# A change to a kernel

A Trainium2 kernel in raw Bass. Each change is traced through the code before it is run; then its result is given, and at the end why.

## The inputs

The reference program's inputs, by name, type and shape:

~~~text
r_dense_features: float32 [2048, 128]
ids: int32 [2048, 26]
tbl_0: float32 [1250, 128]
tbl_1: float32 [1250, 128]
tbl_2: float32 [1000, 128]
tbl_3: float32 [125000, 128]
tbl_4: float32 [12500, 128]
tbl_5: float32 [1000, 128]
tbl_6: float32 [1250, 128]
tbl_7: float32 [1250, 128]
tbl_8: float32 [12500, 128]
tbl_9: float32 [1250, 128]
tbl_10: float32 [1000, 128]
tbl_11: float32 [1250, 128]
tbl_12: float32 [1000, 128]
tbl_13: float32 [1000, 128]
tbl_14: float32 [1000, 128]
tbl_15: float32 [1000, 128]
tbl_16: float32 [1250, 128]
tbl_17: float32 [1250, 128]
tbl_18: float32 [12500, 128]
tbl_19: float32 [1000, 128]
tbl_20: float32 [1250, 128]
tbl_21: float32 [12500, 128]
tbl_22: float32 [1250, 128]
tbl_23: float32 [1000, 128]
tbl_24: float32 [12500, 128]
tbl_25: float32 [1000, 128]
W_top1: float32 [607, 512]
b_top1: float32 [512]
W_top2: float32 [512, 256]
b_top2: float32 [256]
W_top3: float32 [256, 1]
~~~

## The kernel

This version passes the check below.

~~~python
from contextlib import ExitStack
import concourse.bass as bass
from concourse import mybir
F32 = mybir.dt.float32
F32R = mybir.dt.float32r
I32 = mybir.dt.int32
U32 = mybir.dt.uint32
ALU = mybir.AluOpType
ACT = mybir.ActivationFunctionType
P = 128
LOOKUP_TABLES = [2, 5, 10, 12, 13, 14, 15, 19]
ROWS = 37
GROUP = 6
FIRST = -41.0
PER_GATHER = 1.34
def build(nc, aps, out):
    ids = aps["ids"]
    B, NTAB = ids.shape
    D = aps["r_dense_features"].shape[1]
    assert D == P
    F = NTAB + 1
    NA = F - 1
    H1 = aps["W_top1"].shape[1]
    H2 = aps["W_top2"].shape[1]
    PAIRS = F * (F - 1) // 2
    TILE = P
    T = 4
    RS = T * TILE
    HALF = RS // 2
    NB = B // RS
    NTILE = B // TILE
    NL = len(LOOKUP_TABLES)
    GATHER_TABLES = [f for f in range(NTAB) if f not in LOOKUP_TABLES]
    NG = len(GATHER_TABLES)
    VP = 125
    KT = aps[f"tbl_{LOOKUP_TABLES[0]}"].shape[0] // VP
    assert all(aps[f"tbl_{f}"].shape[0] == VP * KT for f in LOOKUP_TABLES)
    VP16 = VP // 16 * 16
    CH = 2
    KC = KT // CH
    QUAD = 4
    QW = 32
    NI = HALF // QUAD
    GROUPS_STEP = 8
    STEPS = NI // GROUPS_STEP
    TSTEPS = STEPS // 2
    PER_BANK = 4
    K_PAIR = [(k, min(P, PAIRS - k)) for k in range(0, PAIRS, P)]
    KX = len(K_PAIR)
    NU = 4
    COUPLES_OF = [range(NA // 2 * b // NU, NA // 2 * (b + 1) // NU) for b in range(NU)]
    assert max(len(c) for c in COUPLES_OF) <= 4
    PAIR0 = [F * a - a * (a + 1) // 2 for a in range(F)]
    XGROUPS = [list(range(g, min(g + 4, NG + 1))) for g in range(0, NG + 1, 4)]
    NX = len(XGROUPS)
    RING = 3
    WARM_UP = 16
    assert (NL, NX, TSTEPS, H1 // P, H2 // P) == (8, 5, 4, 4, 2)
    def stages():
        def rows(r, t, *groups):
            for g in groups:
                yield "rows", r, t, g
        def layer(stage, r, h, *blocks):
            for n in blocks:
                yield stage, r, h, n
        for r in range(NB):
            first, last = r == 0, r == NB - 1
            q = r - 1
            for m in range(NL):
                yield "lookup", r, m, 0
                if not first:
                    if m in (0, 1):
                        yield from layer("layer2", q, 0, m)
                    if m == 2:
                        yield from layer("layer3", q, 0, 0)
                    if m in (2, 3):
                        yield from layer("unblock", q, 1, 2 * m - 4, 2 * m - 3)
                    if m == 4:
                        yield from layer("pairs", q, 1, 0, 1, 2)
                    if m in (5, 6):
                        yield from layer("layer1", q, 1, m - 5)
                if m in (5, 6):
                    yield from rows(r, 0, m - 5)
            yield from rows(r, 0, 2)
            if not first:
                yield from layer("layer1", q, 1, 2)
            yield from rows(r, 0, 3, 4)
            if not first:
                yield from layer("layer1", q, 1, 3)
            yield from rows(r, 1, 0)
            for s in range(TSTEPS):
                yield "products", r, 0, s
                yield from rows(r, 1, s + 1)
            if not first:
                yield from layer("layer2", q, 1, 0)
            for s in range(TSTEPS):
                yield "products", r, 1, s
                yield from rows(r, 2, s)
            yield from rows(r, 2, 4)
            if not first:
                yield from layer("layer2", q, 1, 1)
            for s in range(TSTEPS):
                yield "products", r, 2, s
                yield from rows(r, 3, s)
                yield from layer("unblock", r, 0, s)
            yield from rows(r, 3, 4)
            if not first:
                yield from layer("layer3", q, 1, 0)
            for s in range(TSTEPS):
                yield "products", r, 3, s
                if s == 0:
                    yield from layer("pairs", r, 0, 0, 1, 2)
                else:
                    yield from layer("layer1", r, 0, s - 1)
            yield from layer("layer1", r, 0, 3)
            if last:
                yield from layer("unblock", r, 1, 0)
                yield from layer("layer2", r, 0, 0)
                yield from layer("unblock", r, 1, 1, 2)
                yield from layer("layer2", r, 0, 1)
                yield from layer("unblock", r, 1, 3)
                yield from layer("layer3", r, 0, 0)
                yield from layer("pairs", r, 1, 0, 1, 2)
                yield from layer("layer1", r, 1, 0, 1, 2, 3)
                yield from layer("layer2", r, 1, 0, 1)
                yield from layer("layer3", r, 1, 0)
    RING_STAGES = ("rows", "lookup", "unblock", "pairs", "layer1", "layer2", "layer3")
    WORK = {"rows": 0.44, "lookup": 4.1, "unblock": 0.4, "pairs": 0.25, "layer1": 1.75, "layer2": 1.75, "layer3": 0.9,
            "products": 1.8}
    USE = {}
    DONE = []
    done = 12.0
    for stage in stages():
        done += WORK[stage[0]]
        if stage[0] in RING_STAGES:
            USE[stage] = len(USE)
            DONE.append(done)
    def filled(*stage):
        return USE[stage] + 1
    def emptied(*stage):
        return USE[stage] % RING, USE[stage] // RING + 1
    def filled_by(work):
        return sum(d <= work for d in DONE)
    def on_vector(r, h, b):
        return b % 2 == 1 and (h == 0 or r == NB - 1)
    with ExitStack() as ctx:
        def sb(name, shape, dt=F32):
            return ctx.enter_context(nc.sbuf_tensor(name, shape, dt))
        def sem(name):
            return ctx.enter_context(nc.semaphore(name))
        ident = sb("ident", [P, P])
        ids_all = sb("ids_all", [P, NTILE, NTAB], I32)
        ids_round = sb("ids_round", [NTAB, RS], F32R)
        pick = sb("pick", [NTAB, NTAB], F32R)
        vrow_i = sb("vrow_i", [VP, KT], I32)
        vrow = sb("vrow", [VP, KT])
        table_hi = sb("table_hi", [VP, NL, KT, D], F32R)
        table_lo = sb("table_lo", [VP, NL, KT, D], F32R)
        onehot = sb("onehot", [VP, CH, KC, RS], F32R)
        rows = sb("rows", [P, ROWS, D])
        dense = sb("dense", [P, 2, D])
        XT = sb("xt", [D, RS, QW])
        A = sb("A", [P, 2, NA, NI])
        pairs_and_more = sb("pairs_and_more", [NI + NTAB, QUAD, PAIRS])
        x_dense = sb("x_dense", [P, 2, HALF])
        x = sb("x", [P, KX, HALF])
        h1 = sb("h1", [P, H1 // P, HALF])
        w1 = sb("w1", [P, 1 + KX, H1])
        w2 = sb("w2", [P, H1 // P, H2])
        w3 = sb("w3", [P, H2 // P])
        b1 = sb("b1", [P, H1 // P])
        b2 = sb("b2", [P, H2 // P])
        h2 = x[:, 0:H2 // P, :]
        early_a = A[:].rearrange("p h a g -> p (h a g)")
        pairs = pairs_and_more[0:NI]
        beside_pairs = pairs_and_more[NI:].rearrange("p j x -> p (j x)")
        ids_round_i = beside_pairs[:, 0:RS].bitcast(I32)
        y_row = beside_pairs[0:1, RS:RS + HALF]
        W = KT * D
        h1_flat, w1_flat, w2_flat = (t[:].rearrange("p k s -> p (k s)") for t in (h1, w1, w2))
        raw_places = [h1_flat[:, 0:W], early_a[:, 0:W], early_a[:, W:2 * W], early_a[:, 2 * W:3 * W], w1_flat[:, 0:W],
                      w1_flat[:, W:2 * W], w2_flat[:, 0:W]]
        NRAW = len(raw_places)
        raw = [raw_places[m % NRAW][0:VP].rearrange("p (k d) -> p k d", k=KT) for m in range(NL)]
        w1_again = w2_flat[:, 0:H1]
        ring = ctx.enter_context(nc.psum_tensor("ring", [P, RING, 512], F32))
        idb = ctx.enter_context(nc.psum_tensor("idb", [P, RS], F32))
        gram = ctx.enter_context(nc.psum_tensor("gram", [P, 2, 2, 512], F32))
        ids_landed = sem("ids_landed")
        ids_round_landed = sem("ids_round_landed")
        ids_round_ready = sem("ids_round_ready")
        pick_ready = sem("pick_ready")
        idb_ready = sem("idb_ready")
        rows_landed = [[sem(f"rows_landed{q}_{u}") for u in range(NG // GROUP)] for q in range(3)]
        dense_landed = [sem(f"dense_landed{q}") for q in range(2)]
        raw_landed = [sem(f"raw_landed{m}") for m in range(NL)]
        w1_landed = sem("w1_landed")
        weights_landed = sem("weights_landed")
        const_ready = sem("const_ready")
        vrow_ready = sem("vrow_ready")
        pads_cleared = sem("pads_cleared")
        hi_ready = sem("hi_ready")
        lo_ready = sem("lo_ready")
        w1_ready = sem("w1_ready")
        onehot_ready = sem("onehot_ready")
        first_chunk_used = sem("first_chunk_used")
        ring_filled = sem("ring_filled")
        ring_emptied = [sem(f"ring_emptied{q}") for q in range(RING)]
        gram_ready = sem("gram_ready")
        gram_act = sem("gram_act")
        gram_dve = sem("gram_dve")
        y_stored = sem("y_stored")
        block = ctx.enter_context(nc.Block())
        def xt_features(t):
            return XT[:, t * TILE:(t + 1) * TILE, :].rearrange("d s f -> d f s")
        def product_views(t, s, j):
            g0 = (t % 2 * TSTEPS + s) * GROUPS_STEP
            dst = A[QW * j:QW * (j + 1), t // 2, :, g0:g0 + GROUPS_STEP].rearrange("b a (u g) -> b u g a", g=PER_BANK)
            src = gram[QW * j:QW * (j + 1), s % 2, :, 0:PER_BANK * QUAD * NA].rearrange(
                "b u (g x) -> b u g x", g=PER_BANK)[:, :, :, NA * j:NA * (j + 1)]
            return dst, src
        def unblocked_views(b, ps):
            for i, u in enumerate(COUPLES_OF[b]):
                for a, p0 in ((2 * u, 0), (2 * u + 1, NI)):
                    blk = ps[p0:p0 + NI, i * P:(i + 1) * P].rearrange("p (j b) -> p j b", j=QUAD)
                    yield pairs[:, :, PAIR0[a]:PAIR0[a] + NA - a], blk[:, :, a + 1:F]
        def step_index(r, t, s):
            return (r * T + t) * TSTEPS + s
        @block.sync
        def _(sp):
            def load_ids_round(r):
                if r:
                    sp.wait_ge(ids_round_ready, r)
                sp.dma_start(ids_round_i, aps["ids_t"][:, r * RS:(r + 1) * RS]).then_inc(ids_round_landed, 16)
            def load_raw(m):
                if m >= NRAW:
                    sp.wait_ge(lo_ready, m - NRAW + 1)
                src = aps[f"tbl_{LOOKUP_TABLES[m]}"].rearrange("(p k) d -> p k d", k=KT)
                for part in (slice(0, VP16), slice(VP16, VP)):
                    sp.dma_start(raw[m][part], src[part]).then_inc(raw_landed[m], 16)
            def load_dense(k):
                if k >= 2:
                    sp.wait_ge(ring_filled, filled("rows", (k - 2) // T, (k - 2) % T, 0))
                sp.dma_start(dense[:, k % 2], aps["r_dense_features"][k * TILE:(k + 1) * TILE, :]).then_inc(
                    dense_landed[k % 2], 16)
            sp.dma_start(ids_all[:], ids.rearrange("(t p) f -> p t f", p=P)).then_inc(ids_landed, 16)
            load_ids_round(0)
            for m in range(NL):
                load_raw(m)
                if m == 3:
                    load_dense(0)
            load_dense(1)
            load_ids_round(1)
            W1, W2 = aps["W_top1"], aps["W_top2"]
            sp.wait_ge(lo_ready, NL)
            sp.dma_start(w1[:, 0], W1[0:D, :]).then_inc(w1_landed, 16)
            sp.dma_start(w1_again, W1[D + PAIRS:2 * D + PAIRS, :]).then_inc(w1_landed, 16)
            for k, (k0, w) in enumerate(K_PAIR):
                sp.dma_start(w1[0:w, 1 + k], W1[D + k0:D + k0 + w, :]).then_inc(weights_landed, 16)
            with nc.allow_non_contiguous_dma(reason="biases and W3: a few hundred single values, once"):
                sp.dma_start(w3[:], aps["W_top3"].rearrange("(k p) o -> p (k o)", p=P)).then_inc(weights_landed, 16)
                sp.dma_start(b1[:], aps["b_top1"].rearrange("(n p) -> p n", p=P)).then_inc(weights_landed, 16)
                sp.dma_start(b2[:], aps["b_top2"].rearrange("(n p) -> p n", p=P)).then_inc(weights_landed, 16)
            sp.wait_ge(w1_ready, 1)
            sp.dma_start(w2[:], W2.rearrange("(k p) n -> p k n", p=P)).then_inc(weights_landed, 16)
            for k in range(2, NTILE):
                load_dense(k)
                if k % T == 2 and 1 < k // T + 1 < NB:
                    load_ids_round(k // T + 1)
        @block.gpsimd
        def _(pool):
            def lower_part(m):
                pool.wait_ge(hi_ready, m + 1)
                pool.tensor_tensor(table_lo[:, m], raw[m], table_hi[:, m].bitcast(F32), ALU.subtract).then_inc(lo_ready, 1)
            def gathers(k):
                for g, f in enumerate(GATHER_TABLES):
                    i = k * NG + g
                    if i >= ROWS and (g == 0 or group_of(i - ROWS) != group_of(i - ROWS - 1)):
                        pool.wait_ge(ring_filled, filled("rows", *group_of(i - ROWS)))
                    if i % GROUP == 0 and progress_for(i, k) > 0:
                        pool.wait_ge(ring_filled, progress_for(i, k))
                    pool.indirect_dma_start(
                        rows[:, i % ROWS, :], None, aps[f"tbl_{f}"],
                        bass.IndirectOffsetOnAxis(ap=ids_all[:, k, f:f + 1].bitcast(U32), axis=0),
                    ).then_inc(rows_landed[k % 3][g // GROUP], 16)
                    if i % 2 == 1 and i // 2 < NL:
                        lower_part(i // 2)
            def progress_for(i, k):
                if k == 0:
                    return 0
                return min(filled_by(FIRST + PER_GATHER * i), USE["rows", (k - 1) // T, (k - 1) % T, 0])
            def group_of(i):
                k, g = divmod(i, NG)
                return k // T, k % T, (1 + g) // 4
            pool.iota(vrow_i[:], pattern=[[1, KT]], base=0, channel_multiplier=KT).then_inc(const_ready, 1)
            pool.memset(ident[:], 0.0).then_inc(const_ready, 1)
            pool.wait_ge(const_ready, 2)
            pool.affine_select(out=ident[:], in_=ident[:], compare_op=ALU.not_equal, fill=1.0, base=0,
                               pattern=[[-1, P]], channel_multiplier=1).then_inc(const_ready, 1)
            pool.wait_ge(ids_landed, 16)
            for k in range(NTILE):
                gathers(k)
        @block.tensor
        def _(pe):
            def claim(*stage):
                n = USE[stage]
                if n >= RING:
                    pe.wait_ge(ring_emptied[n % RING], n // RING)
                return ring[:, n % RING, :]
            def wait_emptied(*stage):
                place, count = emptied(*stage)
                pe.wait_ge(ring_emptied[place], count)
            def spread_ids(r, m):
                u = r * NL + m
                if m == 0:
                    pe.wait_ge(ids_round_ready, r + 1)
                if u:
                    pe.wait_ge(onehot_ready, CH * u)
                f = LOOKUP_TABLES[m]
                pe.matmul(idb[:], pick[:, f:f + 1].to_broadcast([NTAB, P]), ids_round[:], start=True,
                          stop=True).then_inc(idb_ready, 1)
            def lookup(r, m):
                ps = claim("lookup", r, m, 0)
                u = r * NL + m
                if r == 0:
                    pe.wait_ge(lo_ready, m + 1)
                for c in range(CH):
                    pe.wait_ge(onehot_ready, CH * u + c + 1)
                    for k in range(KC):
                        for part in (table_hi, table_lo):
                            last = pe.matmul(ps, part[:, m, c * KC + k, :], onehot[:, c, k, :],
                                             start=(c == 0 and k == 0 and part is table_hi),
                                             stop=(c == CH - 1 and k == KC - 1 and part is table_lo))
                        if c == CH - 1 and k == 0 and m + 1 < NL:
                            spread_ids(r, m + 1)
                    last.then_inc(first_chunk_used if c == 0 else ring_filled, 1)
            def gathered_first_for(g):
                groups_of = [{(row - 1) // GROUP for row in bank if row} for bank in XGROUPS]
                return sorted(groups_of[g] - set().union(*groups_of[:g]))
            def transpose_rows(r, t, g):
                k = r * T + t
                if g == 0:
                    pe.wait_ge(dense_landed[k % 2], 16 * (k // 2 + 1))
                for u in gathered_first_for(g):
                    pe.wait_ge(rows_landed[k % 3][u], 16 * GROUP * (k // 3 + 1))
                ps = claim("rows", r, t, g)
                for i, row in enumerate(XGROUPS[g]):
                    src = rows[:, (k * NG + row - 1) % ROWS, :] if row else dense[:, k % 2, :]
                    last = pe.transpose(ps[:, i * P:(i + 1) * P], src, ident[:])
                last.then_inc(ring_filled, 1)
            def products(r, t, s):
                n = step_index(r, t, s)
                if s == 0:
                    wait_emptied("rows", r, t, NX - 1)
                if n >= 2:
                    pe.wait_ge(gram_act, n - 1)
                    pe.wait_ge(gram_dve, n - 1)
                for g in range(GROUPS_STEP):
                    col = (g % PER_BANK) * QUAD * NA
                    s0 = t * TILE + (s * GROUPS_STEP + g) * QUAD
                    four = XT[:, s0:s0 + QUAD, :].rearrange("d j f -> d (j f)")
                    last = pe.matmul(gram[:, s % 2, g // PER_BANK, col:col + QUAD * NA], four, XT[:, s0:s0 + QUAD, 0:NA],
                                     start=True, stop=True)
                last.then_inc(gram_ready, 1)
            def unblock(r, h, b):
                if b == 0:
                    n = step_index(r, 2 * h + 1, TSTEPS - 1) + 1
                    pe.wait_ge(gram_act, n)
                    pe.wait_ge(gram_dve, n)
                ps = claim("unblock", r, h, b)
                for i, u in enumerate(COUPLES_OF[b]):
                    couple = A[:, h, 2 * u:2 * u + 2, :].rearrange("p a g -> p (a g)")
                    last = pe.transpose(ps[:, i * P:(i + 1) * P], couple, ident[:])
                last.then_inc(ring_filled, 1)
            def transpose_pairs(r, h, k):
                if k == 0:
                    wait_emptied("unblock", r, h, NU - 2)
                    wait_emptied("unblock", r, h, NU - 1)
                k0, w = K_PAIR[k]
                ps = claim("pairs", r, h, k)
                for j in range(QUAD):
                    last = pe.transpose(ps[0:w, j * NI:(j + 1) * NI], pairs[:, j, k0:k0 + w], ident[0:NI, 0:NI])
                last.then_inc(ring_filled, 1)
            def layer1(r, h, n):
                if n == 0:
                    if r + h == 0:
                        pe.wait_ge(w1_ready, 1)
                        pe.wait_ge(weights_landed, 16 * N_WEIGHTS)
                    wait_emptied("pairs", r, h, len(K_PAIR) - 1)
                ps = claim("layer1", r, h, n)[:, 0:HALF]
                pe.matmul(ps, w1[:, 0, n * P:(n + 1) * P], x_dense[:, h, :], start=True, stop=False)
                for k, (k0, w) in enumerate(K_PAIR):
                    last = pe.matmul(ps, w1[0:w, 1 + k, n * P:(n + 1) * P], x[0:w, k, :], start=False, stop=(k == KX - 1))
                last.then_inc(ring_filled, 1)
            def layer2(r, h, n):
                if n == 0:
                    wait_emptied("layer1", r, h, H1 // P - 1)
                ps = claim("layer2", r, h, n)
                for k in range(H1 // P):
                    last = pe.matmul(ps[:, 0:HALF], w2[:, k, n * P:(n + 1) * P], h1[:, k, :], start=(k == 0),
                                     stop=(k == H1 // P - 1))
                last.then_inc(ring_filled, 1)
            def layer3(r, h):
                wait_emptied("layer2", r, h, H2 // P - 1)
                ps = claim("layer3", r, h, 0)
                for k in range(H2 // P):
                    last = pe.matmul(ps[0:1, 0:HALF], w3[:, k:k + 1], h2[:, k, :], start=(k == 0),
                                     stop=(k == H2 // P - 1))
                last.then_inc(ring_filled, 1)
            pe.wait_ge(const_ready, 3)
            for _ in range(WARM_UP):
                pe.transpose(gram[:, 0, 0, 0:P], ident[:], ident[:])
            pe.wait_ge(pads_cleared, 1)
            pe.wait_ge(pick_ready, 1)
            spread_ids(0, 0)
            for stage, r, a, n in stages():
                if stage == "products" and a == 2 and n == 0 and r + 1 < NB:
                    spread_ids(r + 1, 0)
                if stage == "lookup":
                    lookup(r, a)
                elif stage == "rows":
                    transpose_rows(r, a, n)
                elif stage == "products":
                    products(r, a, n)
                elif stage == "unblock":
                    unblock(r, a, n)
                elif stage == "pairs":
                    transpose_pairs(r, a, n)
                elif stage == "layer1":
                    layer1(r, a, n)
                elif stage == "layer2":
                    layer2(r, a, n)
                elif stage == "layer3":
                    layer3(r, a)
        @block.scalar
        def _(act):
            def bank(*stage):
                act.wait_ge(ring_filled, filled(*stage))
                return ring[:, USE[stage] % RING, :]
            def upper_part(m):
                act.wait_ge(raw_landed[m], 32)
                act.copy(table_hi[:, m], raw[m]).then_inc(hi_ready, 1)
            def store_lookup(r, m):
                ps = bank("lookup", r, m, 0)
                act.copy(XT[:, :, 1 + NG + m], ps).then_inc(ring_emptied[emptied("lookup", r, m, 0)[0]], 1)
            def store_rows(r, t, g):
                ps = bank("rows", r, t, g)
                f0, n = XGROUPS[g][0], len(XGROUPS[g])
                if g == 0:
                    half = x_dense[:, t // 2].rearrange("d (j i) -> d j i", j=QUAD)
                    act.copy(half[:, :, t % 2 * (NI // 2):(t % 2 + 1) * (NI // 2)],
                             ps[:, 0:P].rearrange("d (i j) -> d j i", j=QUAD))
                act.copy(xt_features(t)[:, f0:f0 + n], ps[:, 0:n * P].rearrange("d (f s) -> d f s", f=n)).then_inc(
                    ring_emptied[emptied("rows", r, t, g)[0]], 1)
            def store_products(r, t, s):
                act.wait_ge(gram_ready, step_index(r, t, s) + 1)
                act.copy(*product_views(t, s, 3)).then_inc(gram_act, 1)
            def store_unblocked(r, h, b):
                ps = bank("unblock", r, h, b)
                for dst, src in unblocked_views(b, ps):
                    last = act.copy(dst, src)
                last.then_inc(ring_emptied[emptied("unblock", r, h, b)[0]], 1)
            def store_pairs(r, h, k):
                w = K_PAIR[k][1]
                ps = bank("pairs", r, h, k)
                act.copy(x[0:w, k, :], ps[0:w, 0:HALF]).then_inc(ring_emptied[emptied("pairs", r, h, k)[0]], 1)
            def store_layer(stage, r, h, n, h_next, bias):
                ps = bank(stage, r, h, n)
                act.activation(h_next[:, n, :], ps[:, 0:HALF], ACT.Relu, bias=bias[:, n:n + 1]).then_inc(
                    ring_emptied[emptied(stage, r, h, n)[0]], 1)
            def store_y(r, h):
                n = 2 * r + h
                ps = bank("layer3", r, h, 0)
                if n:
                    act.wait_ge(y_stored, 16 * n)
                act.copy(y_row.rearrange("o (i j) -> o j i", j=QUAD),
                         ps[0:1, 0:HALF].rearrange("o (j i) -> o j i", j=QUAD)).then_inc(
                    ring_emptied[emptied("layer3", r, h, 0)[0]], 1)
                place, count = emptied("layer3", r, h, 0)
                act.wait_ge(ring_emptied[place], count)
                first = r * RS + h * HALF
                act.dma_start(out[first:first + HALF, :].rearrange("s o -> o s"), y_row).then_inc(y_stored, 16)
            act.wait_ge(const_ready, 3)
            act.copy(x[:, 0, 0:P], ident[:])
            act.wait_ge(pads_cleared, 1)
            upper_part(0)
            upper_part(1)
            for stage, r, a, n in stages():
                if stage == "lookup":
                    if r == 0 and a + 2 < NL:
                        upper_part(a + 2)
                    store_lookup(r, a)
                elif stage == "rows":
                    store_rows(r, a, n)
                elif stage == "products":
                    store_products(r, a, n)
                elif stage == "unblock" and not on_vector(r, a, n):
                    store_unblocked(r, a, n)
                elif stage == "pairs":
                    store_pairs(r, a, n)
                elif stage == "layer1":
                    store_layer(stage, r, a, n, h1, b1)
                elif stage == "layer2":
                    store_layer(stage, r, a, n, h2, b2)
                elif stage == "layer3":
                    store_y(r, a)
            act.wait_ge(y_stored, 16 * 2 * NB)
        @block.vector
        def _(dve):
            def one_hot(r, m, chunks=range(CH)):
                u = r * NL + m
                dve.wait_ge(idb_ready, u + 1)
                for c in chunks:
                    if u:
                        if c == 0:
                            dve.wait_ge(first_chunk_used, u)
                        else:
                            dve.wait_ge(ring_filled, filled("lookup", (u - 1) // NL, (u - 1) % NL, 0))
                    dve.tensor_tensor(onehot[:, c], idb[0:VP].unsqueeze(1).to_broadcast([VP, KC, RS]),
                                      vrow[:, c * KC:(c + 1) * KC].unsqueeze(2).to_broadcast([VP, KC, RS]),
                                      ALU.is_equal).then_inc(onehot_ready, 1)
            def ids_of_round(r):
                dve.wait_ge(ids_round_landed, 16 * (r + 1))
                if r:
                    dve.wait_ge(idb_ready, NL * r)
                dve.tensor_copy(ids_round[:], ids_round_i).then_inc(ids_round_ready, 1)
            def store_products(r, t, s):
                dve.wait_ge(gram_ready, step_index(r, t, s) + 1)
                dve.tensor_copy(*product_views(t, s, 0))
                dve.tensor_copy(*product_views(t, s, 1))
                dve.tensor_copy(*product_views(t, s, 2)).then_inc(gram_dve, 1)
            def store_unblocked(r, h, b):
                dve.wait_ge(ring_filled, filled("unblock", r, h, b))
                place, _ = emptied("unblock", r, h, b)
                for dst, src in unblocked_views(b, ring[:, place, :]):
                    last = dve.tensor_copy(dst, src)
                last.then_inc(ring_emptied[place], 1)
            dve.memset(XT[:, :, F:QW], 0.0).then_inc(pads_cleared, 1)
            dve.wait_ge(const_ready, 1)
            dve.tensor_copy(vrow[:], vrow_i[:]).then_inc(vrow_ready, 1)
            dve.wait_ge(const_ready, 3)
            dve.tensor_copy(pick[:], ident[0:NTAB, 0:NTAB]).then_inc(pick_ready, 1)
            ids_of_round(0)
            dve.wait_ge(vrow_ready, 1)
            one_hot(0, 0)
            for stage, r, a, n in stages():
                if stage == "lookup" and a + 1 < NL:
                    one_hot(r, a + 1)
                elif stage == "lookup" and r == 0:
                    dve.wait_ge(w1_landed, 32)
                    dve.tensor_tensor(w1[:, 0], w1[:, 0], w1_again, ALU.add).then_inc(w1_ready, 1)
                    ids_of_round(1)
                elif stage == "lookup" and r + 1 < NB:
                    ids_of_round(r + 1)
                elif stage == "unblock" and on_vector(r, a, n):
                    store_unblocked(r, a, n)
                elif stage == "products":
                    store_products(r, a, n)
                    if r + 1 < NB and a >= 2 and n == 1:
                        one_hot(r + 1, 0, [a - 2])
N_WEIGHTS = 7
_OUTS = [((2048, 1), 'float32')]
_INS = (["r_dense_features", "ids"] + [f"tbl_{i}" for i in range(26)]
        + ["W_top1", "b_top1", "W_top2", "b_top2", "W_top3"])
def w1_order():
    ntab, d = 26, P
    nf = ntab + 1
    feature_of = [0] + [f + 1 for f in range(ntab) if f not in LOOKUP_TABLES] + [f + 1 for f in LOOKUP_TABLES]
    row_of = {ab: d + i for i, ab in enumerate((a, b) for a in range(nf) for b in range(a + 1, nf))}
    pair_rows = [row_of[tuple(sorted((feature_of[a], feature_of[b])))] for a in range(nf) for b in range(a + 1, nf)]
    return list(range(d)) + pair_rows + list(range(d + len(pair_rows), 2 * d + len(pair_rows)))
def kernel(**inputs):
    import numpy as np
    import concourse.bacc as bacc
    from concourse import mybir as mb
    from concourse.bass_utils import run_bass_kernel_spmd
    nc = bacc.Bacc("TRN2", target_bir_lowering=False, num_devices=1)
    arrays, aps = {}, {}
    laid_out = {name: inputs[name] for name in _INS}
    laid_out["ids_t"] = np.asarray(inputs["ids"]).T
    laid_out["W_top1"] = np.asarray(inputs["W_top1"])[w1_order()]
    for name in laid_out:
        a = np.ascontiguousarray(laid_out[name])
        arrays[f"in_{name}"] = a
        aps[name] = nc.dram_tensor(f"in_{name}", a.shape, mb.dt.from_np(a.dtype), kind="ExternalInput").ap()
    shape, dtype = _OUTS[0]
    out = nc.dram_tensor("out_y", shape, mb.dt.from_np(np.dtype(dtype)), kind="ExternalOutput").ap()
    build(nc, aps, out)
    r = run_bass_kernel_spmd(nc, [arrays], core_ids=[0])
    return r.results[0]["out_y"]
~~~

## The check

Each version is built for the chip and then run in the instruction-level simulator with its race detector on. The run must end, and the outputs must be finite and agree with the reference within bounds. A version can fail by a data race, a semaphore race, a deadlock, NaN or inf, wrong values, a read of memory that it has not written, or a refusal by the build. The simulator fills memory that was never written with NaN and refuses most reads of bytes that still belong to an earlier tile.

## Change 1, to the kernel above

~~~diff
--- before.py
+++ after.py
@@ -63,49 +63,68 @@
         def layer(stage, r, h, *blocks):
             for n in blocks:
                 yield stage, r, h, n
-        for r in range(NB):
-            first, last = r == 0, r == NB - 1
-            q = r - 1
+        def first_round():
+            for m in range(NL):
+                yield "lookup", 0, m, 0
+                if m >= 5:
+                    yield from rows(0, 0, *[(0, 1), (2, 3), (4,)][m - 5])
+            yield from rows(0, 1, 0)
+            for s in range(TSTEPS):
+                yield "products", 0, 0, s
+                yield from rows(0, 1, s + 1)
+            for s in range(TSTEPS):
+                yield "products", 0, 1, s
+            yield from layer("unblock", 0, 0, *range(NU))
+            yield from rows(0, 2, 0)
+            yield from layer("pairs", 0, 0, 0, 1, 2)
+            for n in range(H1 // P):
+                yield from layer("layer1", 0, 0, n)
+                yield from rows(0, 2, n + 1)
+            for s in range(TSTEPS):
+                yield "products", 0, 2, s
+                if s < 2:
+                    yield from layer("layer2", 0, 0, s)
+                else:
+                    yield from rows(0, 3, s - 2)
+            yield from layer("layer3", 0, 0, 0)
+            yield from rows(0, 3, 2, 3, 4)
+            for s in range(TSTEPS):
+                yield "products", 0, 3, s
+        def a_round(r):
+            q, last = r - 1, r == NB - 1
             for m in range(NL):
                 yield "lookup", r, m, 0
-                if not first:
-                    if m in (0, 1):
-                        yield from layer("layer2", q, 0, m)
-                    if m == 2:
-                        yield from layer("layer3", q, 0, 0)
-                    if m in (2, 3):
-                        yield from layer("unblock", q, 1, 2 * m - 4, 2 * m - 3)
-                    if m == 4:
-                        yield from layer("pairs", q, 1, 0, 1, 2)
-                    if m in (5, 6):
-                        yield from layer("layer1", q, 1, m - 5)
+                if q > 0 and m in (0, 1):
+                    yield from layer("layer2", q, 0, m)
+                if q > 0 and m == 2:
+                    yield from layer("layer3", q, 0, 0)
+                if m in (2, 3):
+                    yield from layer("unblock", q, 1, 2 * m - 4, 2 * m - 3)
+                if m == 4:
+                    yield from layer("pairs", q, 1, 0, 1, 2)
                 if m in (5, 6):
+                    yield from layer("layer1", q, 1, m - 5)
                     yield from rows(r, 0, m - 5)
             yield from rows(r, 0, 2)
-            if not first:
-                yield from layer("layer1", q, 1, 2)
+            yield from layer("layer1", q, 1, 2)
             yield from rows(r, 0, 3, 4)
-            if not first:
-                yield from layer("layer1", q, 1, 3)
+            yield from layer("layer1", q, 1, 3)
             yield from rows(r, 1, 0)
             for s in range(TSTEPS):
                 yield "products", r, 0, s
                 yield from rows(r, 1, s + 1)
-            if not first:
-                yield from layer("layer2", q, 1, 0)
+            yield from layer("layer2", q, 1, 0)
             for s in range(TSTEPS):
                 yield "products", r, 1, s
                 yield from rows(r, 2, s)
             yield from rows(r, 2, 4)
-            if not first:
-                yield from layer("layer2", q, 1, 1)
+            yield from layer("layer2", q, 1, 1)
             for s in range(TSTEPS):
                 yield "products", r, 2, s
                 yield from rows(r, 3, s)
                 yield from layer("unblock", r, 0, s)
             yield from rows(r, 3, 4)
-            if not first:
-                yield from layer("layer3", q, 1, 0)
+            yield from layer("layer3", q, 1, 0)
             for s in range(TSTEPS):
                 yield "products", r, 3, s
                 if s == 0:
@@ -124,8 +143,11 @@
                 yield from layer("layer1", r, 1, 0, 1, 2, 3)
                 yield from layer("layer2", r, 1, 0, 1)
                 yield from layer("layer3", r, 1, 0)
+        yield from first_round()
+        for r in range(1, NB):
+            yield from a_round(r)
     RING_STAGES = ("rows", "lookup", "unblock", "pairs", "layer1", "layer2", "layer3")
-    WORK = {"rows": 0.44, "lookup": 4.1, "unblock": 0.4, "pairs": 0.25, "layer1": 1.75, "layer2": 1.75, "layer3": 0.9,
+    WORK = {"rows": 0.44, "lookup": 3.7, "unblock": 0.4, "pairs": 0.25, "layer1": 1.75, "layer2": 1.75, "layer3": 0.9,
             "products": 1.8}
     USE = {}
     DONE = []
@@ -150,8 +172,7 @@
             return ctx.enter_context(nc.semaphore(name))
         ident = sb("ident", [P, P])
         ids_all = sb("ids_all", [P, NTILE, NTAB], I32)
-        ids_round = sb("ids_round", [NTAB, RS], F32R)
-        pick = sb("pick", [NTAB, NTAB], F32R)
+        ids_spread = sb("ids_spread", [P, RS], I32)
         vrow_i = sb("vrow_i", [VP, KT], I32)
         vrow = sb("vrow", [VP, KT])
         table_hi = sb("table_hi", [VP, NL, KT, D], F32R)
@@ -161,7 +182,7 @@
         dense = sb("dense", [P, 2, D])
         XT = sb("xt", [D, RS, QW])
         A = sb("A", [P, 2, NA, NI])
-        pairs_and_more = sb("pairs_and_more", [NI + NTAB, QUAD, PAIRS])
+        pairs_and_more = sb("pairs_and_more", [NI + 1, QUAD, PAIRS])
         x_dense = sb("x_dense", [P, 2, HALF])
         x = sb("x", [P, KX, HALF])
         h1 = sb("h1", [P, H1 // P, HALF])
@@ -174,8 +195,7 @@
         early_a = A[:].rearrange("p h a g -> p (h a g)")
         pairs = pairs_and_more[0:NI]
         beside_pairs = pairs_and_more[NI:].rearrange("p j x -> p (j x)")
-        ids_round_i = beside_pairs[:, 0:RS].bitcast(I32)
-        y_row = beside_pairs[0:1, RS:RS + HALF]
+        y_row = beside_pairs[:, 0:HALF]
         W = KT * D
         h1_flat, w1_flat, w2_flat = (t[:].rearrange("p k s -> p (k s)") for t in (h1, w1, w2))
         raw_places = [h1_flat[:, 0:W], early_a[:, 0:W], early_a[:, W:2 * W], early_a[:, 2 * W:3 * W], w1_flat[:, 0:W],
@@ -187,9 +207,7 @@
         idb = ctx.enter_context(nc.psum_tensor("idb", [P, RS], F32))
         gram = ctx.enter_context(nc.psum_tensor("gram", [P, 2, 2, 512], F32))
         ids_landed = sem("ids_landed")
-        ids_round_landed = sem("ids_round_landed")
-        ids_round_ready = sem("ids_round_ready")
-        pick_ready = sem("pick_ready")
+        ids_spread_landed = sem("ids_spread_landed")
         idb_ready = sem("idb_ready")
         rows_landed = [[sem(f"rows_landed{q}_{u}") for u in range(NG // GROUP)] for q in range(3)]
         dense_landed = [sem(f"dense_landed{q}") for q in range(2)]
@@ -211,6 +229,8 @@
         gram_dve = sem("gram_dve")
         y_stored = sem("y_stored")
         block = ctx.enter_context(nc.Block())
+        def idb_bank(m):
+            return idb[:] if m % 2 == 0 else gram[:, 0, 1, :]
         def xt_features(t):
             return XT[:, t * TILE:(t + 1) * TILE, :].rearrange("d s f -> d f s")
         def product_views(t, s, j):
@@ -228,10 +248,13 @@
             return (r * T + t) * TSTEPS + s
         @block.sync
         def _(sp):
-            def load_ids_round(r):
-                if r:
-                    sp.wait_ge(ids_round_ready, r)
-                sp.dma_start(ids_round_i, aps["ids_t"][:, r * RS:(r + 1) * RS]).then_inc(ids_round_landed, 16)
+            def spread_ids(u):
+                if u:
+                    sp.wait_ge(idb_ready, u)
+                r, m = divmod(u, NL)
+                f = LOOKUP_TABLES[m]
+                src = aps["ids_t"][f:f + 1, r * RS:(r + 1) * RS].to_broadcast([P, RS])
+                sp.dma_start(ids_spread[:], src).then_inc(ids_spread_landed, 16)
             def load_raw(m):
                 if m >= NRAW:
                     sp.wait_ge(lo_ready, m - NRAW + 1)
@@ -244,13 +267,18 @@
                 sp.dma_start(dense[:, k % 2], aps["r_dense_features"][k * TILE:(k + 1) * TILE, :]).then_inc(
                     dense_landed[k % 2], 16)
             sp.dma_start(ids_all[:], ids.rearrange("(t p) f -> p t f", p=P)).then_inc(ids_landed, 16)
-            load_ids_round(0)
+            spread_ids(0)
             for m in range(NL):
                 load_raw(m)
-                if m == 3:
+                if m == 2:
+                    spread_ids(1)
+                if m == 4:
                     load_dense(0)
+                if m == 6:
+                    spread_ids(2)
             load_dense(1)
-            load_ids_round(1)
+            for m in range(3, NL + 1):
+                spread_ids(m)
             W1, W2 = aps["W_top1"], aps["W_top2"]
             sp.wait_ge(lo_ready, NL)
             sp.dma_start(w1[:, 0], W1[0:D, :]).then_inc(w1_landed, 16)
@@ -263,15 +291,17 @@
                 sp.dma_start(b2[:], aps["b_top2"].rearrange("(n p) -> p n", p=P)).then_inc(weights_landed, 16)
             sp.wait_ge(w1_ready, 1)
             sp.dma_start(w2[:], W2.rearrange("(k p) n -> p k n", p=P)).then_inc(weights_landed, 16)
-            for k in range(2, NTILE):
-                load_dense(k)
-                if k % T == 2 and 1 < k // T + 1 < NB:
-                    load_ids_round(k // T + 1)
+            for r in range(NB):
+                for m in range(2, NL + 1):
+                    if 0 < r and r * NL + m < NB * NL:
+                        spread_ids(r * NL + m)
+                for t in range(2, T + 2):
+                    if r * T + t < NTILE:
+                        load_dense(r * T + t)
+                    if t == T and r + 1 < NB:
+                        spread_ids((r + 1) * NL + 1)
         @block.gpsimd
         def _(pool):
-            def lower_part(m):
-                pool.wait_ge(hi_ready, m + 1)
-                pool.tensor_tensor(table_lo[:, m], raw[m], table_hi[:, m].bitcast(F32), ALU.subtract).then_inc(lo_ready, 1)
             def gathers(k):
                 for g, f in enumerate(GATHER_TABLES):
                     i = k * NG + g
@@ -283,8 +313,6 @@
                         rows[:, i % ROWS, :], None, aps[f"tbl_{f}"],
                         bass.IndirectOffsetOnAxis(ap=ids_all[:, k, f:f + 1].bitcast(U32), axis=0),
                     ).then_inc(rows_landed[k % 3][g // GROUP], 16)
-                    if i % 2 == 1 and i // 2 < NL:
-                        lower_part(i // 2)
             def progress_for(i, k):
                 if k == 0:
                     return 0
@@ -310,15 +338,6 @@
             def wait_emptied(*stage):
                 place, count = emptied(*stage)
                 pe.wait_ge(ring_emptied[place], count)
-            def spread_ids(r, m):
-                u = r * NL + m
-                if m == 0:
-                    pe.wait_ge(ids_round_ready, r + 1)
-                if u:
-                    pe.wait_ge(onehot_ready, CH * u)
-                f = LOOKUP_TABLES[m]
-                pe.matmul(idb[:], pick[:, f:f + 1].to_broadcast([NTAB, P]), ids_round[:], start=True,
-                          stop=True).then_inc(idb_ready, 1)
             def lookup(r, m):
                 ps = claim("lookup", r, m, 0)
                 u = r * NL + m
@@ -331,8 +350,6 @@
                             last = pe.matmul(ps, part[:, m, c * KC + k, :], onehot[:, c, k, :],
                                              start=(c == 0 and k == 0 and part is table_hi),
                                              stop=(c == CH - 1 and k == KC - 1 and part is table_lo))
-                        if c == CH - 1 and k == 0 and m + 1 < NL:
-                            spread_ids(r, m + 1)
                     last.then_inc(first_chunk_used if c == 0 else ring_filled, 1)
             def gathered_first_for(g):
                 groups_of = [{(row - 1) // GROUP for row in bank if row} for bank in XGROUPS]
@@ -411,11 +428,7 @@
             for _ in range(WARM_UP):
                 pe.transpose(gram[:, 0, 0, 0:P], ident[:], ident[:])
             pe.wait_ge(pads_cleared, 1)
-            pe.wait_ge(pick_ready, 1)
-            spread_ids(0, 0)
             for stage, r, a, n in stages():
-                if stage == "products" and a == 2 and n == 0 and r + 1 < NB:
-                    spread_ids(r + 1, 0)
                 if stage == "lookup":
                     lookup(r, a)
                 elif stage == "rows":
@@ -440,6 +453,14 @@
             def upper_part(m):
                 act.wait_ge(raw_landed[m], 32)
                 act.copy(table_hi[:, m], raw[m]).then_inc(hi_ready, 1)
+            def lay_out_ids(r, m):
+                u = r * NL + m
+                act.wait_ge(ids_spread_landed, 16 * (u + 1))
+                if u >= 2:
+                    act.wait_ge(onehot_ready, CH * (u - 1))
+                if r and m == 1:
+                    act.wait_ge(gram_dve, step_index(r - 1, T - 1, 2) + 1)
+                act.copy(idb_bank(m), ids_spread[:]).then_inc(idb_ready, 1)
             def store_lookup(r, m):
                 ps = bank("lookup", r, m, 0)
                 act.copy(XT[:, :, 1 + NG + m], ps).then_inc(ring_emptied[emptied("lookup", r, m, 0)[0]], 1)
@@ -483,17 +504,21 @@
             act.wait_ge(const_ready, 3)
             act.copy(x[:, 0, 0:P], ident[:])
             act.wait_ge(pads_cleared, 1)
+            lay_out_ids(0, 0)
             upper_part(0)
-            upper_part(1)
             for stage, r, a, n in stages():
                 if stage == "lookup":
-                    if r == 0 and a + 2 < NL:
-                        upper_part(a + 2)
+                    if a + 1 < NL:
+                        lay_out_ids(r, a + 1)
+                    if r == 0 and a + 1 < NL:
+                        upper_part(a + 1)
                     store_lookup(r, a)
                 elif stage == "rows":
                     store_rows(r, a, n)
                 elif stage == "products":
                     store_products(r, a, n)
+                    if r + 1 < NB and a == 2 and n == 0:
+                        lay_out_ids(r + 1, 0)
                 elif stage == "unblock" and not on_vector(r, a, n):
                     store_unblocked(r, a, n)
                 elif stage == "pairs":
@@ -507,6 +532,9 @@
             act.wait_ge(y_stored, 16 * 2 * NB)
         @block.vector
         def _(dve):
+            def lower_part(m):
+                dve.wait_ge(hi_ready, m + 1)
+                dve.tensor_tensor(table_lo[:, m], raw[m], table_hi[:, m].bitcast(F32), ALU.subtract).then_inc(lo_ready, 1)
             def one_hot(r, m, chunks=range(CH)):
                 u = r * NL + m
                 dve.wait_ge(idb_ready, u + 1)
@@ -516,14 +544,9 @@
                             dve.wait_ge(first_chunk_used, u)
                         else:
                             dve.wait_ge(ring_filled, filled("lookup", (u - 1) // NL, (u - 1) % NL, 0))
-                    dve.tensor_tensor(onehot[:, c], idb[0:VP].unsqueeze(1).to_broadcast([VP, KC, RS]),
+                    dve.tensor_tensor(onehot[:, c], idb_bank(m)[0:VP].unsqueeze(1).to_broadcast([VP, KC, RS]),
                                       vrow[:, c * KC:(c + 1) * KC].unsqueeze(2).to_broadcast([VP, KC, RS]),
                                       ALU.is_equal).then_inc(onehot_ready, 1)
-            def ids_of_round(r):
-                dve.wait_ge(ids_round_landed, 16 * (r + 1))
-                if r:
-                    dve.wait_ge(idb_ready, NL * r)
-                dve.tensor_copy(ids_round[:], ids_round_i).then_inc(ids_round_ready, 1)
             def store_products(r, t, s):
                 dve.wait_ge(gram_ready, step_index(r, t, s) + 1)
                 dve.tensor_copy(*product_views(t, s, 0))
@@ -538,20 +561,17 @@
             dve.memset(XT[:, :, F:QW], 0.0).then_inc(pads_cleared, 1)
             dve.wait_ge(const_ready, 1)
             dve.tensor_copy(vrow[:], vrow_i[:]).then_inc(vrow_ready, 1)
-            dve.wait_ge(const_ready, 3)
-            dve.tensor_copy(pick[:], ident[0:NTAB, 0:NTAB]).then_inc(pick_ready, 1)
-            ids_of_round(0)
             dve.wait_ge(vrow_ready, 1)
             one_hot(0, 0)
+            lower_part(0)
             for stage, r, a, n in stages():
                 if stage == "lookup" and a + 1 < NL:
                     one_hot(r, a + 1)
+                    if r == 0:
+                        lower_part(a + 1)
                 elif stage == "lookup" and r == 0:
                     dve.wait_ge(w1_landed, 32)
                     dve.tensor_tensor(w1[:, 0], w1[:, 0], w1_again, ALU.add).then_inc(w1_ready, 1)
-                    ids_of_round(1)
-                elif stage == "lookup" and r + 1 < NB:
-                    ids_of_round(r + 1)
                 elif stage == "unblock" and on_vector(r, a, n):
                     store_unblocked(r, a, n)
                 elif stage == "products":
~~~

### Trace

**Step 1. The hunks.**
- `stages`: round 0 gets its own order, with half 0 carried to `layer3` inside the round. Rounds 1–3 skip `layer2/3(q,0)` for q=0.
- `WORK["lookup"]` 4.1→3.7: feeds `filled_by` in the gather pacing.
- `ids_round` and `pick` are removed; `ids_spread` [128,512] I32 is added.
- `pairs_and_more` has 65 partitions; `y_row` is partition 64, columns 0:256.
- Three semaphores are removed; `ids_spread_landed` is added.
- `idb_bank(m)`: `idb` for even m, `gram[:,0,1,:]` for odd m.
- SP: `spread_ids(u)`, a broadcast DMA, and a new load order.
- Pool loses `lower_part`. PE loses `spread_ids` and the `pick_ready` wait.
- ACT: `lay_out_ids` is added, and `upper_part` runs one ahead instead of two.
- DVE gains `lower_part`, reads `idb_bank(m)`, and loses `ids_of_round`.

The sizes are NB=4, NTILE=16, NG=18, NI=64.

**Step 2. Space and operands.** `ids_spread` adds 2048 bytes per partition; `ids_round` (2048) and `pick` (104) go. PSUM stays at 3+1+4 banks. The DMA is I32 to I32, so there is no cast on SP. Its source repeats one row, which the Trainium skill (DMA: Bandwidth & Descriptors) allows for a source. `act.copy(idb_bank(m), ids_spread[:])` writes fp32, a 4-byte type, into PSUM. Ids index tables of VP·KT rows and are exact in fp32. On an int32 stream input to ScalarE the Trainium skill does not say; the printed lines show no refusal. DVE `lower_part` has two SBUF inputs, both starting at partition 0.

**Step 3. `ids_spread`.** SP issues u=0, 1, 2, 3..8, 9, 10..16, 17, 18..24, 25, 26..31 (`r*NL+m < 32`). ACT lays out u=0, 1..7, 8 (after products(0,2,0)), 9..15, 16, and so on to 31. The sequences match. Can DMA u overwrite the buffer under copy u−1? `sp.wait_ge(idb_ready, u)` needs that copy complete. The same wait keeps one DMA in flight, so `16*(u+1)` means DMA u landed. `idb_ready` now has ACT as its only incrementer.

**Step 4. The id banks between ACT and DVE.** Copy u reuses the bank of u−2. `act.wait_ge(onehot_ready, CH*(u-1))` is 2 for u=2 (both chunks of u=0), 14 for u=8 (u=6 done) and 60 for u=31 (u=29 done). DVE reads after `idb_ready ≥ u+1`. While ACT writes u, DVE can only be reading u−1, which sits in the other bank. All 128×512 elements are written before the `[0:VP]` read.

**Step 5. `gram[:,0,1,:]` against the products.** PE writes this bank at even s for g=4..7. DVE reads quadrants 0–2 and ACT reads quadrant 3.
- Products after lookups: `products(r,0,0)` follows `lookup(r,7)`, which waits `onehot_ready ≥ 2u+2`, so the last DVE read of the ids has ended.
- Lookups after products: the last even step is (r−1,3,2), index 14 for r=1. `lay_out_ids(1,1)` waits `gram_dve ≥ 15`, which covers the DVE reads. ACT itself waited `gram_ready ≥ 15`, which covers the PE write.
- ACT's own read of step 14 precedes the write on the same engine, with the step-15 copy between them. No semaphore covers it. The Trainium skill (PSUM — Partial Sum Buffer) states that the ScalarE queue is strict FIFO, and that a collision of a ScalarE access needs a second engine. This is a write after a read, and the read is issued two instructions earlier.
- Round 0: the warm-up transposes write `gram[:,0,0,0:P]`, a different bank from the one u=1 fills.
- The product matmuls use `start=True`, so ACT's leftover ids are overwritten in the columns that are read.

**Step 6. Start-up, any cycle?**
- ACT: lay(0), upper(0), then per lookup a: lay(a+1), upper(a+1), store(a).
- DVE: one_hot(0), lower(0), then one_hot(a+1), lower(a+1).
- PE `lookup(0,0)` needs `lo_ready ≥ 1` and `onehot_ready` 1 and 2, all produced ahead of DVE's `first_chunk_used` wait.
- SP `spread_ids(1)` needs idb 1, and `spread_ids(2)` needs idb 2; lay(1) depends only on DMA 1.
- `load_raw(7)` needs `lo_ready ≥ 1`.
- `spread_ids(8)` needs lay(7), issued at lookup 6, after `store_rows(0,0,0..1)`. Those need dense 0, already issued, and the k=0 gathers, which are unpaced.
- `lo_ready ≥ 8` comes at DVE's lookup 6. The `w1` loads follow, and DVE waits for them at lookup 7.

Every wait points to earlier work.

**Step 7. SP's later order.**
- r=0: dense 2, 3 and 4 wait on rows(0,0,0), (0,1,0) and (0,2,0). `spread_ids(9)` needs lay(8), after products(0,2,0), which needs only dense 2. Dense 5 waits on rows(0,3,0), whose dense 3 is already out.
- r=1: spreads 10..16 need the lookups of round 1 and rows(1,0,0..1), fed by dense 4. Dense 6 is first needed at rows(1,2,0).
- r=3: spreads 26..31, then dense 14 and 15.

`layer1(0,0,0)` waits for 7 weight DMAs: 3 pair blocks, w3, b1, b2 and w2, equal to `N_WEIGHTS`. All are issued before dense 2.

**Step 8. Gathers.** The removed block took only `hi_ready` waits. Pacing is capped by `USE["rows", tile k−1, 0]`, so the new `WORK` value cannot block tile k. Slot reuse for i=54 (tile 3) waits on i=17, that is rows(0,0,4). PE has passed its tile-0 `rows_landed[0]` waits by then. For i=71 the wait concerns i=34, in tile 1, which is earlier than rows(0,3,·).

**Step 9. Buffers under the new round 0.**
- `raw` aliases: DVE now reads them, and `lo_ready` has one incrementer. `h1` (raw 0 and 7) and `A` (raw 1–3) are written only after PE passed `lo_ready ≥ 8` at lookup 7.
- `pairs`: unblock b=0,2 run on ACT and b=1,3 on DVE, writing disjoint columns. `transpose_pairs` waits emptied(2) and emptied(3). The next writer, unblock(0,1), is filled after those transposes.
- `x`/`h2`: the order is pairs, layer1 ×4, layer2 ×2, layer3, each behind `wait_emptied` or `ring_filled`. pairs(0,1) comes in round 1.
- `x_dense[:,0]` is complete at rows(0,1,0) and rewritten at rows(1,0,0), after layer1(0,0,3).
- `products(0,2,0)` and `products(0,3,0)` follow rows(0,2,4) and rows(0,3,4), which they wait on.
- `store_y` order is (0,0), (0,1), (1,0), … (3,1), so n runs 0..7 and agrees with `16*n`. `y_row` on partition 64 is apart from `pairs` on 0–63.
- DVE's early `one_hot(1,0,[0])` after products(0,2,1) needs lay(8), which ACT issues one step earlier.

Every half passes each layer exactly once.

**Step 10. Weighing.** No cycle, unwritten read or cross-engine conflict was found. The riskiest new access is ACT's write of ids into `gram[:,0,1,:]`. It is closed by `act.wait_ge(gram_dve, step_index(r - 1, T - 1, 2) + 1)` on one side and by PE's `onehot_ready` wait on the other. Two doubts remain: the same-engine write after read in step 5, and the int32 input to `act.copy`. The forecast is that this version passes.

Verdict before the run: it passes the check (chance of passing: 80 in 100).

### Result

The version failed with a data race.

~~~text
RaceCondition: Single-core race (core 0)
WRITE(gram) without proper synchronization with prior op READ(gram) which is Activation instruction #88, but this WRITE is only synchronized with Activation instructions through #87.
Prior Instruction I-3652 : ACT TensorCopy wait:S[gram_ready]>=15 out=[dt.float32@A_set+321200:[[3328, 32], [1, 8], [64, 26]]] in=[dt.float32@gram_set+196686:[[2048, 32], [512, 2], [104, 4], [1, 26]]]  update:S[gram_act]++1
Current Instruction I-3658 : ACT TensorCopy wait:S[gram_dve]>=15 out=[dt.float32@gram_set+512:[[2048, 128], [1, 512]]] in=[dt.int32@ids_spread_set:[[512, 128], [1, 512]]]  update:S[idb_ready]++1
~~~

## Trying a fix

Step 5 left this access open. ACT's step-14 read of `gram`, instruction #88 (I-3652), has only the `gram_ready` wait and increments `gram_act`; the write I-3658 waits for `gram_dve` at 15 but never for `gram_act` at 15, so its ACT ordering ends at #87.

~~~diff
--- before.py
+++ after.py
@@ -461,4 +461,5 @@
                 if r and m == 1:
                     act.wait_ge(gram_dve, step_index(r - 1, T - 1, 2) + 1)
+                    act.wait_ge(gram_act, step_index(r - 1, T - 1, 2) + 1)
                 act.copy(idb_bank(m), ids_spread[:]).then_inc(idb_ready, 1)
             def store_lookup(r, m):
~~~

The added wait requires completion of ACT's even-step read before the bank is refilled, at counts 15, 31 and 47. Those increments are issued earlier on ACT, so no cycle arises. The following step's increment may also have arrived, but it is ordered after the counted ones, the pattern of PE's `gram_act` waits. No space changes. The main risk is a race in rounds 1 to 3 that this early stop hid; tracing their buffers found none. Chance of passing: 88 in 100.

The patched version passed the check.

The run confirms that the added wait satisfies the race detector and that no further fault shows in the simulator; the patched version was not run on a chip. The patch cures the fault and keeps the whole change. It gives up only a possible overlap of the id write with ACT's own last read of that bank. Waiting in the same place for the step-15 count would also cover the read, with more order than needed.

## Why change 1 failed

The deciding rule comes from the message: a write must be ordered after the completion of an earlier read of the same bytes, even when both are on one engine. In the original kernel only PE wrote `gram`, and `products` waited on both engines' counts.

Harm on a chip is not settled (not run). The Trainium skill (PSUM — Partial Sum Buffer) calls the ScalarE queue strict FIFO and ties collisions of ScalarE's accesses to two engines; neither statement is a completion order.

The trace in hindsight. Step 5 found the exact pair, wrote "No semaphore covers it", then answered it with "the ScalarE queue is strict FIFO", though step 10 kept it as a doubt. That took issue order for completion order. The Trainium skill (ScalarE: Activation LUTs) states that back-to-back ACTIVATEs overlap. The code showed the gap: `products` guards its writes to `gram`, from step 2 on, with both `gram_act` and `gram_dve`, while `lay_out_ids` kept only the second. `store_y` also makes ACT wait on its own increment.

Step 10 was false in calling the write "closed by `act.wait_ge(gram_dve, ...)`"; that line covers quadrants 0–2 only.

Step 8 has a slip: i=71 issues no slot wait, since rows 33 and 34 share a group; the wait stands at i=70. Step 7 has another harmless one: spread 16 needs `lay_out_ids(1, 7)`, which ACT issues at lookup(1,6), after rows(1,0,0) but before rows(1,0,1).

The other doubt, the int32 input to `act.copy`, is also in the patched version. The build and simulator accept it; the chip is not run.

To carry over. Compare the new waits with those of the buffer's existing writer, and for such a write by a compute engine count a missing one as an open race unless another chain of waits, an explicit drain or that TensorE order covers it.
